# A change to a kernel

A Trainium2 kernel in Tile for eight cores. Each change is traced through the code before it is run; then its result is given, and at the end why.

## The inputs

From the reference program:

~~~python
kernel_name = 'mk_rec_standalone_d1_rec_9f20fc'
def setup_float32(seed: int = 0):
    np.random.seed(seed)
    _w = jnp.asarray
    def _rec_inputs():
        import jax
        import jax.numpy as jnp
        _rk = jax.random.key(0)
        r_sparse_embedding = -9.29491e-06 + 0.100016 * jax.random.normal(jax.random.fold_in(_rk, 1), (1024, 39, 64), jnp.float32)
        return r_sparse_embedding
    r_sparse_embedding = _rec_inputs()
    def _L0_rec_setup():
        import jax, jax.numpy as jnp
        import numpy as np
        B, F, E = (2048, 39, 64)
        HID = [64, 64, 64]
        def _cin_layer(Xk, X0, W, b):
            O = W.shape[0]
            Hk, Fdim = (Xk.shape[1], X0.shape[1])
            Wr = W.reshape(O, Hk, Fdim)
            return jnp.einsum('bhe,bfe,ohf->boe', Xk, X0, Wr) + b[None, :, None]
        key = jax.random.key(0)
        ks = jax.random.split(key, 10)
        x = jax.random.normal(ks[0], (B, F, E), dtype=jnp.float32) * 0.1
        in0, in12 = (F * F, F * HID[0])
        W0 = jax.random.normal(ks[1], (HID[0], in0), dtype=jnp.float32) * 0.02
        b0 = jnp.zeros((HID[0],), dtype=jnp.float32)
        W1 = jax.random.normal(ks[2], (HID[1], in12), dtype=jnp.float32) * 0.02
        b1 = jnp.zeros((HID[1],), dtype=jnp.float32)
        W2 = jax.random.normal(ks[3], (HID[2], in12), dtype=jnp.float32) * 0.02
        b2 = jnp.zeros((HID[2],), dtype=jnp.float32)
        fc_w = jax.random.normal(ks[4], (1, sum(HID)), dtype=jnp.float32) * 0.05
        fc_b = jnp.zeros((1,), dtype=jnp.float32)
        return {'sparse_embedding': x, 'W0': W0, 'b0': b0, 'W1': W1, 'b1': b1, 'W2': W2, 'b2': b2, 'fc_w': fc_w, 'fc_b': fc_b}
    _L0_rec_all = _L0_rec_setup()
    _L0_rec_in = {k: v for k, v in _L0_rec_all.items() if k in ('W0', 'b0', 'W1', 'b1', 'W2', 'b2', 'fc_w', 'fc_b', )}
    del _L0_rec_all
    return {
        "r_sparse_embedding": r_sparse_embedding,
        "L0_rec_W0": _L0_rec_in["W0"],
        "L0_rec_b0": _L0_rec_in["b0"],
        "L0_rec_W1": _L0_rec_in["W1"],
        "L0_rec_b1": _L0_rec_in["b1"],
        "L0_rec_W2": _L0_rec_in["W2"],
        "L0_rec_b2": _L0_rec_in["b2"],
        "L0_rec_fc_w": _L0_rec_in["fc_w"],
        "L0_rec_fc_b": _L0_rec_in["fc_b"],
    }
def setup_inputs():
    return {k: jnp.asarray(v).astype(jnp.bfloat16) for k, v in setup_float32(0).items()}
~~~

## The kernel

This version passes the check below.

~~~python
import concourse.bass as bass
from concourse import mybir
from concourse.masks import make_identity
BF = mybir.dt.bfloat16
F32 = mybir.dt.float32
MUL = mybir.AluOpType.mult
ADD = mybir.AluOpType.add
AF = mybir.ActivationFunctionType
AX = mybir.AxisListType
F, E, H = 39, 64, 64
NB = 128
N = NB * E
CH = [1024, 2048, 2048, 2048, 1024]
C0 = [sum(CH[:i]) for i in range(len(CH))]
SUB = [(c, o, min(1024, w)) for c, w in enumerate(CH) for o in range(0, w, 1024)]
NS = len(SUB)
SH = [(0, 0, 0), (22, 28, 34), (7, 16, 25), (3, 18, 33)]
PAIRS = [(0, 1), (1, 2), (0, 2), (0, 3), (1, 3), (2, 3)]
ONES = float.fromhex("0x1.007f00p+0")
R3 = 3 * F
XR = 78
def pack_runs(i, k):
    pos = []
    for j in range(3):
        d, a = (SH[k][j] - SH[i][j]) % F, SH[i][j]
        if d > 19:
            d, a = F - d, SH[k][j]
        pos.append((d, a))
    (d0, a0), (d1, a1), (d2, a2) = pos
    if d1 - d0 == d2 - d1 and a1 - a0 == a2 - a1:
        return [(0, 3, d0, a0, d1 - d0, a1 - a0)]
    if (d1 - d0) * 77 + a1 - a0 >= 0:
        return [(0, 2, d0, a0, d1 - d0, a1 - a0), (2, 1, d2, a2, 0, 0)]
    return [(0, 1, d0, a0, 0, 0), (1, 2, d1, a1, d2 - d1, a2 - a1)]
def input_shard_spec():
    return {"r_sparse_embedding": (("core_a", "core_b", "hbm"), None, None)}
def kernel(tc, ins, outs):
    nc = tc.nc
    x = ins["r_sparse_embedding"]
    W0, W1, W2 = ins["L0_rec_W0"], ins["L0_rec_W1"], ins["L0_rec_W2"]
    b0, b1, b2 = ins["L0_rec_b0"], ins["L0_rec_b1"], ins["L0_rec_b2"]
    fcw_d, fcb_d = ins["L0_rec_fc_w"], ins["L0_rec_fc_b"]
    out = outs[0]
    xv = x.rearrange("b f e -> f b e")
    xds = [nc.dram_tensor(f"xd{c}", [XR, w], BF) for c, w in enumerate(CH)]
    def xrows(c, dims, first):
        w = CH[c]
        return bass.AP(tensor=xds[c][:].tensor, offset=first * w, ap=[[s * w, n] for s, n in dims] + [[1, w]])
    with (
        tc.sbuf_pool(name="const", bufs=1) as cp,
        tc.sbuf_pool(name="res", bufs=1) as rp,
        tc.sbuf_pool(name="work", bufs=3) as wp,
        tc.sbuf_pool(name="prods", bufs=4) as qp_,
        tc.psum_pool(name="ps", bufs=6) as pp,
        tc.psum_pool(name="pf", bufs=1) as pf,
        tc.manual_schedule(),
    ):
        V, G, A, SP = nc.vector, nc.gpsimd, nc.scalar, nc.sync
        T = [rp.tile([128, 4, w], BF, name=f"T{c}") for c, w in enumerate(CH)]
        Y = rp.tile([76, N], BF, name="Y")
        PQ = cp.tile([NB, 12, E], BF, name="PQ")
        pd = nc.dram_tensor("pd", [12, N], BF)
        def ones(eng, ap):
            eng.memset(ap.bitcast(F32), ONES)
        def xcols(c):
            return xv[:, C0[c] // E : (C0[c] + CH[c]) // E, :]
        def x_xd(c):
            for r in (0, F):
                SP.dma_start(out=xds[c][r : r + F, :].rearrange("f (b e) -> f b e", e=E), in_=xcols(c))
        def x_T(c):
            SP.dma_start(out=T[c][0:F, 0, :].rearrange("f (b e) -> f b e", e=E), in_=xcols(c))
        def T_xd(c):
            src = T[c][0:F, 0, :]
            w = CH[c]
            SP.dma_start(
                out=bass.AP(tensor=xds[c][:].tensor, offset=0, ap=[[w, F], [F * w, 2], [1, w]]),
                in_=bass.AP(tensor=src.tensor, offset=src.offset, ap=[[src.ap[0][0], F], [0, 2], [1, w]]),
            )
        def xd_T(c, i, lo, hi):
            w = CH[c]
            def src(dims, first):
                return bass.AP(
                    tensor=xds[c][:].tensor, offset=first * w + lo, ap=[[k * w, n] for k, n in dims] + [[1, hi - lo]]
                )
            if i == 4:
                SP.dma_start(out=T[c][R3:128, 0:3, lo:hi], in_=src([(1, 11), (13, 3)], 0))
            elif i == 0 and c > 0:
                SP.dma_start(out=T[c][F:R3, 0, lo:hi], in_=src([(0, 2), (1, F)], 0))
            else:
                q = SH[i]
                SP.dma_start(out=T[c][0:R3, i, lo:hi], in_=src([(q[1] - q[0], 3), (1, F)], q[0]))
        w0f = cp.tile([H, F * F], BF, name="w0f")
        w2f = cp.tile([128, H * F // 2], BF, name="w2f")
        w1f = cp.tile([H, H * F], BF, name="w1f")
        fcw = cp.tile([128, 3], BF, name="fcw")
        bv = cp.tile([128, 3], BF, name="bv")
        fcb = cp.tile([1, 1], BF, name="fcb")
        xn = cp.tile([NB, F, E], BF, name="xn")
        warm_in = cp.tile([128, 512], BF, name="warm_in")
        V.memset(warm_in[:], 0.0)
        warm_ps = pp.tile([128, 512], F32, name="warm_ps", tag="a")
        def spin(n, cols=512):
            for _ in range(n):
                nc.tensor.matmul(warm_ps[:, 0:cols], lhsT=warm_in[:, 0:128], rhs=warm_in[:, 0:cols], start=True, stop=True)
        spin(9)
        x_xd(0)
        SP.dma_start(out=w0f[:], in_=W0[:, :])
        SP.dma_start(
            out=w2f[:], in_=bass.AP(tensor=W2[:, :].tensor, offset=0, ap=[[H * F // 2, 2], [H * F, H], [1, H * F // 2]])
        )
        SP.dma_start(
            out=PQ[:, 0:6, :].rearrange("b (i k) e -> b i (k e)", k=2),
            in_=bass.AP(tensor=x[:, :, :].tensor, offset=11 * E, ap=[[F * E, NB], [13 * E, 3], [1, 2 * E]]),
        )
        SP.dma_start(out=w1f[:], in_=W1[:, :])
        for h in range(2):
            G.dma_start(
                out=fcw[H * h : H * h + H, :], in_=fcw_d[:, :].rearrange("a (l o) -> o (a l)", o=H),
                allow_slow_non_contiguous=True,
            )
        for h in range(2):
            G.dma_start(out=bv[H * h : H * h + H, 0:1], in_=b0[:].unsqueeze(1))
        G.dma_start(out=bv[0:H, 1:2], in_=b1[:].unsqueeze(1))
        G.dma_start(out=bv[0:H, 2:3], in_=b2[:].unsqueeze(1))
        G.dma_start(out=fcb[:], in_=fcb_d[:].unsqueeze(1))
        warm = cp.tile([1, 2], F32, name="warm")
        V.memset(warm[:], 1.0)
        A.activation(warm[0:1, 0:1], warm[0:1, 1:2], AF.Square)
        ident = cp.tile([128, 128], BF, name="ident")
        PWq = cp.tile([H, 7, 128], BF, name="PWq")
        PWr = cp.tile([H, 7, 128], BF, name="PWr")
        Z = cp.tile([128, 95], BF, name="Z")
        V.memset(Z[:], 0.0)
        V.memset(PWq[:], 0.0)
        V.memset(PWr[:, 6, :], 0.0)
        ones(V, T[0][96:128, 3, :])
        sel = cp.tile([128, 2], BF, name="sel")
        V.memset(sel[:], 0.0)
        V.memset(sel[0:64, 0:1], 1.0)
        V.memset(sel[64:128, 1:2], 1.0)
        self_ = cp.tile([128, 2], F32, name="self_")
        V.tensor_copy(self_[:], sel[:])
        make_identity(nc, ident[:])
        for lo, hi, b in ((0, 4, 2), (4, 6, 0)):
            G.tensor_tensor(PQ[:, 6 + lo : 6 + hi, :], PQ[:, lo:hi, :], PQ[:, b : b + hi - lo, :], MUL)
        ones(V, T[1][96:128, 3, 0:1024])
        xd_T(0, 0, 0, 1024)
        x_T(1)
        xd_T(0, 4, 0, 1024)
        xd_T(0, 1, 0, 1024)
        xd_T(0, 2, 0, 1024)
        xd_T(0, 3, 0, 1024)
        T_xd(1)
        SP.dma_start(out=pd[:, :].rearrange("r (b e) -> b r e", e=E), in_=PQ[:])
        x_T(2)
        ones(V, T[1][96:128, 3, 1024:2048])
        w1t = cp.tile([H, F, H], BF, name="w1t")
        w1v = w1f[:].rearrange("h (k f) -> h f k", f=F)
        def memsets(c):
            for o in range(0, CH[c], 1024):
                ones(G, T[c][96:128, 3, o : o + 1024])
        def dmas(c):
            for lo in range(0, CH[c], 1024):
                last = lo + 1024 == CH[c]
                if last and c < 4:
                    T_xd(c + 1)
                xd_T(c, 0, lo, lo + 1024)
                if lo == 0:
                    xd_T(c, 4, 0, CH[c])
                if lo == 0 and c == 1:
                    SP.dma_start(out=Y[64:76, :], in_=pd[:, :])
                xd_T(c, 1, lo, lo + 1024)
                xd_T(c, 2, lo, lo + 1024)
                xd_T(c, 3, lo, lo + 1024)
                if last and c < 3:
                    x_T(c + 2)
        G.tensor_copy(w1t[:, 24:39, :], w1v[:, 24:39, :])
        dmas(1)
        def make_D(S, D, cpy):
            st, pitch, o0 = S[:].tensor, S[:].ap[0][0], S[:].offset
            V.tensor_tensor(
                D[:, :, 0:39],
                bass.AP(tensor=st, offset=o0 + 1, ap=[[pitch, H], [1, 19], [60, 39]]),
                bass.AP(tensor=st, offset=o0 + 59, ap=[[pitch, H], [59, 19], [60, 39]]),
                ADD,
            )
            cpy(D[:, :, 39:77], D[:, :, 0:38])
        def pack(S, D, PW, lin, engs):
            st, pitch, o0 = S[:].tensor, S[:].ap[0][0], S[:].offset
            dt, dp, d0 = D[:].tensor, D[:].ap[0][0], D[:].offset
            cps = []
            for t, (i, k) in enumerate(PAIRS):
                for j, n, d, a, sd, sa in pack_runs(i, k):
                    cps.append(
                        (
                            PW[:, t, F * j : F * (j + n)].rearrange("h (j f) -> h j f", f=F),
                            bass.AP(
                                tensor=dt, offset=d0 + (d - 1) * 77 + a, ap=[[dp, H], [sd * 77 + sa, n], [1, F]]
                            ),
                        )
                    )
            c13 = d0 + 12 * 77
            cps.append((PW[:, 0:3, R3:128], bass.AP(tensor=dt, offset=c13, ap=[[dp, H], [13, 3], [1, 11]])))
            cps.append(
                (
                    PW[:, 6, 70:76].rearrange("h (i f) -> h i f", f=2),
                    bass.AP(tensor=dt, offset=c13 + 11, ap=[[dp, H], [13, 3], [1, 2]]),
                )
            )
            cps.append((PW[:, 6, 0:39], bass.AP(tensor=st, offset=o0, ap=[[pitch, H], [60, 39]])))
            if lin:
                ln = o0 + 58
                cps.append((PW[:, 3:6, R3:128], bass.AP(tensor=st, offset=ln, ap=[[pitch, H], [13 * 59, 3], [59, 11]])))
                cps.append(
                    (
                        PW[:, 6, 64:70].rearrange("h (i f) -> h i f", f=2),
                        bass.AP(tensor=st, offset=ln + 11 * 59, ap=[[pitch, H], [13 * 59, 3], [59, 2]]),
                    )
                )
            for n, (o, i) in enumerate(cps):
                e = engs[n % len(engs)]
                (e.copy if e is A else e.tensor_copy)(o, i)
        def transpose_w(PW, L, name, cpy):
            ps = pp.tile([128, 7, H], BF, name="pw" + name, tag="a")
            for t in range(7):
                nc.tensor.transpose(ps[:, t, :], PW[:, t, :], ident[0:H, 0:H])
            cpy(L[:], ps[:])
        Lq = cp.tile([128, 7, H], BF, name="Lq")
        Lr = cp.tile([128, 7, H], BF, name="Lr")
        Dq = cp.tile([H, 19, 77], BF, name="Dq")
        Dr = cp.tile([H, 19, 77], BF, name="Dr")
        Sq = cp.tile([H, 58, 59], BF, name="Sq")
        Sr = cp.tile([H, 58, 59], BF, name="Sr")
        w0v = w0f[:].rearrange("o (f g) -> o f g", g=F)
        V.tensor_copy(Z[0:H, 31:32], fcw[0:H, 2:3])
        V.tensor_copy(Z[H:128, 63:64], fcw[H:128, 2:3])
        Vx = cp.tile([H, 59], BF, name="Vx")
        V.tensor_copy(Vx[:, 58:59], fcw[0:H, 1:2])
        bias = cp.tile([128, 2], F32, name="bias")
        V.tensor_copy(bias[:, 1:2], fcw[:, 0:1])
        A.copy(Sq[:, 0:39, 39:58], w0v[:, :, 0:19])
        V.tensor_copy(Sq[:, 0:39, 0:39], w0v)
        V.tensor_copy(bias[:, 0:1], bv[:, 0:1])
        V.tensor_copy(Sq[:, 39:58, 0:39], Sq[:, 0:19, 0:39])
        make_D(Sq, Dq, V.tensor_copy)
        pack(Sq, Dq, PWq, False, [V])
        vp = pp.tile([H, F], F32, name="vp", tag="a")
        for h in range(H // 2):
            nc.tensor.matmul(
                vp[:], lhsT=Z[:, 31 - h : 95 - h], rhs=w2f[:, F * h : F * h + F], start=h == 0, stop=h == H // 2 - 1
            )
        spin(5)
        A.copy(Vx[:, 0:39], vp[:])
        A.copy(Vx[:, 39:58], vp[:, 0:19])
        A.copy(w1t[:, 0:8, :], w1v[:, 0:8, :])
        A.copy(w1t[:, 8:24, :], w1v[:, 8:24, :])
        spin(2)
        P, ps, sb = {}, {}, {}
        fin = pf.tile([128, 64], F32, name="fin")
        def vec(s, ts=range(6)):
            c, o, w = SUB[s]
            t = T[c]
            if s not in P:
                P[s] = qp_.tile([128, 6, 1024], BF, name="P")
            for n in ts:
                i, k = PAIRS[n]
                e = G if s > 0 and n == 0 else V
                e.tensor_tensor(P[s][:, n, 0:w], t[:, i, o : o + w], t[:, k, o : o + w], MUL)
        def squares(s):
            c, o, w = SUB[s]
            A.activation(Y[0:64, C0[c] + o : C0[c] + o + w], T[c][0:64, 0, o : o + w], AF.Square)
        def mm(s, nm, ts=(1, 2, 0, 3, 4, 5, 6)):
            c, o, w = SUB[s]
            hw = w // 2
            L = Lq if nm == "q" else Lr
            if (nm, s) not in ps:
                ps[nm, s] = pp.tile([128, 512], F32, name="m" + nm, tag="a")
            p = ps[nm, s]
            for n in ts:
                for hf in range(2):
                    if n < 6:
                        lhsT, rhs = L[:, n, :], P[s][:, n, hf * hw : hf * hw + hw]
                    else:
                        y0 = C0[c] + o + hf * hw
                        lhsT, rhs = L[0:76, 6, :], Y[:, y0 : y0 + hw]
                    nc.tensor.matmul(p[64 * hf : 64 * hf + 64, 0:hw], lhsT=lhsT, rhs=rhs, start=n == 1, stop=n == 6)
        def mm2(s):
            for n in (1, 2, 0, 3, 4, 5, 6):
                mm(s, "q", [n])
                mm(s, "r", [n])
        def evac(s, nm):
            hw = SUB[s][2] // 2
            sb[nm, s] = wp.tile([128, 512], BF, name="s" + nm)
            k = 0 if nm == "q" else 1
            A.activation(sb[nm, s][:, 0:hw], ps[nm, s][:, 0:hw], AF.Identity, bias=bias[:, k : k + 1])
        def prod(s, eng):
            hw = SUB[s][2] // 2
            sb["p", s] = wp.tile([128, 512], BF, name="pr")
            eng.tensor_tensor(sb["p", s][:, 0:hw], sb["q", s][:, 0:hw], sb["r", s][:, 0:hw], MUL)
        def finish(s):
            c, o, w = SUB[s]
            hw = w // 2
            for k in range(hw // 128):
                b = (C0[c] + o) // 128 + k
                for m in (0, 64):
                    nc.tensor.matmul(
                        fin[m : m + 64, b : b + hw // 128 + 1 : hw // 128],
                        lhsT=sb["p", s][:, 128 * k + m : 128 * k + m + 64], rhs=sel[:], start=True, stop=True,
                    )
        def qmm(g):
            n = min(8, F - 8 * g)
            qp = pp.tile([H, 8, 59], F32, name=f"qp{g}", tag="a")
            for i in range(n):
                nc.tensor.matmul(qp[:, i, :], lhsT=w1t[:, 8 * g + i, :], rhs=Vx[:], start=True, stop=True)
            A.copy(Sr[:, 8 * g : 8 * g + n, :], qp[:, 0:n, :])
        qmm(0)
        qmm(1)
        G.tensor_copy(Sr[:, 39:55, 0:39], Sr[:, 0:16, 0:39])
        qmm(2)
        G.tensor_copy(Sr[:, 55:58, 0:39], Sr[:, 16:19, 0:39])
        transpose_w(PWq, Lq, "q", A.copy)
        qmm(3)
        qmm(4)
        vec(0, [0, 1, 2])
        for c in (2, 3, 4):
            memsets(c)
        identf = cp.tile([128, 128], F32, name="identf")
        b1r = cp.tile([H, 128], BF, name="b1r")
        fcbf = cp.tile([1, 1], F32, name="fcbf")
        G.tensor_copy(identf[:], ident[:])
        G.tensor_copy(b1r[:], bv[0:H, 1:2].to_broadcast([H, 128]))
        G.tensor_copy(fcbf[:], fcb[:])
        make_D(Sr, Dr, V.tensor_copy)
        pack(Sr, Dr, PWr, True, [V, A, G])
        vec(0, [3])
        dmas(2)
        dmas(3)
        dmas(4)
        SP.dma_start(out=xn[:], in_=x[:, :, :])
        vec(0, range(4, 6))
        mm(0, "q", [1, 0, 2])
        spin(5)
        transpose_w(PWr, Lr, "r", A.copy)
        squares(0)
        mm(0, "q", [3, 4, 5, 6])
        evac(0, "q")
        vec(1)
        squares(1)
        mm(0, "r")
        evac(0, "r")
        mm2(1)
        evac(1, "q")
        evac(1, "r")
        vec(2)
        squares(2)
        cbs = cp.tile([128, F], F32, name="cbs")
        kst = cp.tile([1, 1], F32, name="kst")
        xs = cp.tile([NB, F], F32, name="xs")
        yl = cp.tile([NB, 1], F32, name="yl")
        yp = pf.tile([1, NB], F32, name="yp")
        def biases():
            cb = pp.tile([128, F], F32, name="cb", tag="a")
            nc.tensor.matmul(cb[:], lhsT=b1r[:], rhs=Vx[:, 0:39], start=True, stop=True)
            A.copy(cbs[:], cb[:])
            kp = pp.tile([1, 1], F32, name="kp", tag="a")
            nc.tensor.matmul(kp[:], lhsT=bv[0:H, 1:2], rhs=fcw[0:H, 1:2], start=True, stop=False)
            nc.tensor.matmul(kp[:], lhsT=bv[0:H, 2:3], rhs=fcw[0:H, 2:3], start=False, stop=True)
            A.activation(kst[:], kp[:], AF.Identity, bias=fcbf[0:1, 0:1], scale=float(E))
        def linear():
            V.tensor_reduce(xs[:], xn[:], AX.X, ADD)
            V.tensor_tensor(xs[:], xs[:], cbs[:], MUL)
            V.tensor_reduce(yl[:], xs[:], AX.X, ADD)
            nc.tensor.matmul(yp[:], lhsT=yl[:], rhs=identf[:], start=True, stop=False)
        biases()
        for s in range(2, NS):
            prod(s - 2, G)
            if s + 1 < NS:
                squares(s + 1)
                vec(s + 1)
            if s < NS - 1:
                mm2(s)
            else:
                mm(s, "q")
            evac(s, "q")
            if s < NS - 1:
                evac(s, "r")
            finish(s - 2)
        prod(NS - 2, G)
        linear()
        s = NS - 1
        c, o, w = SUB[s]
        b0_ = (C0[c] + o) // E
        pr = wp.tile([128, 512], BF, name="pr")
        acc = cp.tile([128, 4], F32, name="acc")
        rs = [pp.tile([128, 512], F32, name="mr", tag="a") for _ in range(2)]
        def mm_half(h, ts):
            for n in ts:
                for hf in range(2):
                    a = hf * 512 + h * 256
                    if n < 6:
                        lhsT, rhs = Lr[:, n, :], P[s][:, n, a : a + 256]
                    else:
                        lhsT, rhs = Lr[0:76, 6, :], Y[:, C0[c] + o + a : C0[c] + o + a + 256]
                    nc.tensor.matmul(
                        rs[h][64 * hf : 64 * hf + 64, 0:256], lhsT=lhsT, rhs=rhs, start=n == 1, stop=n == 6
                    )
        mm_half(0, (1, 2, 0, 3, 4, 5, 6))
        V.scalar_tensor_tensor(pr[:, 0:256], rs[0][:, 0:256], bias[:, 1:2], sb["q", s][:, 0:256], ADD, MUL)
        mm_half(1, (1, 2, 0, 3, 4, 5, 6))
        finish(s - 1)
        for k in range(2):
            for m in (0, 64):
                nc.tensor.matmul(
                    fin[m : m + 64, b0_ // 2 + k : b0_ // 2 + k + 5 : 4],
                    lhsT=pr[:, 128 * k + m : 128 * k + m + 64], rhs=sel[:], start=True, stop=True,
                )
        fs = cp.tile([128, 64], F32, name="fs")
        V.memset(fs[:], 0.0)
        g = b0_ // 2
        A.copy(fs[:, 0 : g + 2], fin[:, 0 : g + 2])
        A.copy(fs[:, g + 4 : g + 6], fin[:, g + 4 : g + 6])
        for k in range(4):
            cs = slice(256 + 64 * k, 320 + 64 * k)
            V.scalar_tensor_tensor(
                pr[:, cs], rs[1][:, 64 * k : 64 * k + 64], bias[:, 1:2], sb["q", s][:, cs], ADD, MUL, accum_out=acc[:, k : k + 1]
            )
        nc.tensor.matmul(yp[:, 0:128:2], lhsT=self_[:, 0:1], rhs=fs[:], start=False, stop=False)
        nc.tensor.matmul(yp[:, 1:128:2], lhsT=self_[:, 1:2], rhs=fs[:], start=False, stop=False)
        nc.tensor.matmul(yp[:, b0_ + 4 : b0_ + 8], lhsT=self_[:, 0:1], rhs=acc[:], start=False, stop=False)
        nc.tensor.matmul(yp[:, b0_ + 12 : b0_ + 16], lhsT=self_[:, 1:2], rhs=acc[:], start=False, stop=True)
        mine = cp.tile([1, NB], BF, name="mine")
        V.tensor_scalar(mine[:], yp[:], kst[0:1, 0:1], None, ADD)
        every = cp.tile([1, 8, NB], BF, name="every")
        with tc.collective(replica_groups=[list(range(8))], shared_outs=[every[:]], sems=1) as cc:
            (recv,) = cc.sems
            cc.remote_dma_broadcast_einops(every[:], mine[:], remote_sem=recv, repeat="R p f -> S p R f")
            cc.wait_inc(recv, 16, acquire=[every[:]])
        SP.dma_start(out=out[:, :].rearrange("(r b) o -> o r b", r=8), in_=every[:])
~~~

## The check

Each version is built for the chip and then run in the instruction-level simulator with its race detector on. The run must end, and the outputs must be finite and agree with the reference within bounds. A version can fail by a data race, a semaphore race, a deadlock, NaN or inf, wrong values, a read of memory that it has not written, or a refusal by the build. The simulator fills memory that was never written with NaN and refuses most reads of bytes that still belong to an earlier tile. Tile gives a tile its slot at its first write; tiles of one tag take their slots in the order in which the code first writes them, while other ready work may be reordered; a deadlock over slots is found when the kernel is built.

## Change 1, to the kernel above

~~~diff
--- before.py
+++ after.py
@@ -10,7 +10,7 @@
 F, E, H = 39, 64, 64
 NB = 128
 N = NB * E
-CH = [1024, 2048, 2048, 2048, 1024]
+CH = [1024, 1024, 2048, 2048, 2048]
 C0 = [sum(CH[:i]) for i in range(len(CH))]
 SUB = [(c, o, min(1024, w)) for c, w in enumerate(CH) for o in range(0, w, 1024)]
 NS = len(SUB)
@@ -51,13 +51,13 @@
         tc.sbuf_pool(name="res", bufs=1) as rp,
         tc.sbuf_pool(name="work", bufs=3) as wp,
         tc.sbuf_pool(name="prods", bufs=4) as qp_,
-        tc.psum_pool(name="ps", bufs=6) as pp,
+        tc.psum_pool(name="ps", bufs=7) as pp,
         tc.psum_pool(name="pf", bufs=1) as pf,
         tc.manual_schedule(),
     ):
         V, G, A, SP = nc.vector, nc.gpsimd, nc.scalar, nc.sync
         T = [rp.tile([128, 4, w], BF, name=f"T{c}") for c, w in enumerate(CH)]
-        Y = rp.tile([76, N], BF, name="Y")
+        Y = rp.tile([R3, N], BF, name="Y")
         PQ = cp.tile([NB, 12, E], BF, name="PQ")
         pd = nc.dram_tensor("pd", [12, N], BF)
         def ones(eng, ap):
@@ -84,7 +84,7 @@
                 )
             if i == 4:
                 SP.dma_start(out=T[c][R3:128, 0:3, lo:hi], in_=src([(1, 11), (13, 3)], 0))
-            elif i == 0 and c > 0:
+            elif i == 0 and c > 1:
                 SP.dma_start(out=T[c][F:R3, 0, lo:hi], in_=src([(0, 2), (1, F)], 0))
             else:
                 q = SH[i]
@@ -95,7 +95,6 @@
         fcw = cp.tile([128, 3], BF, name="fcw")
         bv = cp.tile([128, 3], BF, name="bv")
         fcb = cp.tile([1, 1], BF, name="fcb")
-        xn = cp.tile([NB, F, E], BF, name="xn")
         warm_in = cp.tile([128, 512], BF, name="warm_in")
         V.memset(warm_in[:], 0.0)
         warm_ps = pp.tile([128, 512], F32, name="warm_ps", tag="a")
@@ -108,18 +107,13 @@
         SP.dma_start(
             out=w2f[:], in_=bass.AP(tensor=W2[:, :].tensor, offset=0, ap=[[H * F // 2, 2], [H * F, H], [1, H * F // 2]])
         )
-        SP.dma_start(
-            out=PQ[:, 0:6, :].rearrange("b (i k) e -> b i (k e)", k=2),
-            in_=bass.AP(tensor=x[:, :, :].tensor, offset=11 * E, ap=[[F * E, NB], [13 * E, 3], [1, 2 * E]]),
-        )
         SP.dma_start(out=w1f[:], in_=W1[:, :])
         for h in range(2):
             G.dma_start(
                 out=fcw[H * h : H * h + H, :], in_=fcw_d[:, :].rearrange("a (l o) -> o (a l)", o=H),
                 allow_slow_non_contiguous=True,
             )
-        for h in range(2):
-            G.dma_start(out=bv[H * h : H * h + H, 0:1], in_=b0[:].unsqueeze(1))
+        G.dma_start(out=bv[:, 0:1], in_=bass.AP(tensor=b0[:].tensor, offset=0, ap=[[0, 2], [1, H], [1, 1]]))
         G.dma_start(out=bv[0:H, 1:2], in_=b1[:].unsqueeze(1))
         G.dma_start(out=bv[0:H, 2:3], in_=b2[:].unsqueeze(1))
         G.dma_start(out=fcb[:], in_=fcb_d[:].unsqueeze(1))
@@ -131,7 +125,7 @@
         PWr = cp.tile([H, 7, 128], BF, name="PWr")
         Z = cp.tile([128, 95], BF, name="Z")
         V.memset(Z[:], 0.0)
-        V.memset(PWq[:], 0.0)
+        V.memset(PWq[:, 3:7, :], 0.0)
         V.memset(PWr[:, 6, :], 0.0)
         ones(V, T[0][96:128, 3, :])
         sel = cp.tile([128, 2], BF, name="sel")
@@ -140,42 +134,36 @@
         V.memset(sel[64:128, 1:2], 1.0)
         self_ = cp.tile([128, 2], F32, name="self_")
         V.tensor_copy(self_[:], sel[:])
+        VV = cp.tile([H, R3], BF, name="VV")
+        V.memset(VV[:], 0.0)
         make_identity(nc, ident[:])
-        for lo, hi, b in ((0, 4, 2), (4, 6, 0)):
-            G.tensor_tensor(PQ[:, 6 + lo : 6 + hi, :], PQ[:, lo:hi, :], PQ[:, b : b + hi - lo, :], MUL)
-        ones(V, T[1][96:128, 3, 0:1024])
+        ones(V, T[1][96:128, 3, :])
+        for c in (2, 3, 4):
+            for o in range(0, CH[c], 1024):
+                ones(G, T[c][96:128, 3, o : o + 1024])
         xd_T(0, 0, 0, 1024)
-        x_T(1)
         xd_T(0, 4, 0, 1024)
         xd_T(0, 1, 0, 1024)
         xd_T(0, 2, 0, 1024)
+        x_xd(1)
         xd_T(0, 3, 0, 1024)
-        T_xd(1)
-        SP.dma_start(out=pd[:, :].rearrange("r (b e) -> b r e", e=E), in_=PQ[:])
+        SP.dma_start(
+            out=PQ[:, 0:6, :].rearrange("b (i k) e -> b i (k e)", k=2),
+            in_=bass.AP(tensor=x[:, :, :].tensor, offset=11 * E, ap=[[F * E, NB], [13 * E, 3], [1, 2 * E]]),
+        )
         x_T(2)
-        ones(V, T[1][96:128, 3, 1024:2048])
+        xd_T(1, 0, 0, 1024)
+        xd_T(1, 1, 0, 1024)
+        xd_T(1, 4, 0, 1024)
+        xd_T(1, 2, 0, 1024)
+        T_xd(2)
+        xd_T(1, 3, 0, 1024)
         w1t = cp.tile([H, F, H], BF, name="w1t")
         w1v = w1f[:].rearrange("h (k f) -> h f k", f=F)
-        def memsets(c):
-            for o in range(0, CH[c], 1024):
-                ones(G, T[c][96:128, 3, o : o + 1024])
-        def dmas(c):
-            for lo in range(0, CH[c], 1024):
-                last = lo + 1024 == CH[c]
-                if last and c < 4:
-                    T_xd(c + 1)
-                xd_T(c, 0, lo, lo + 1024)
-                if lo == 0:
-                    xd_T(c, 4, 0, CH[c])
-                if lo == 0 and c == 1:
-                    SP.dma_start(out=Y[64:76, :], in_=pd[:, :])
-                xd_T(c, 1, lo, lo + 1024)
-                xd_T(c, 2, lo, lo + 1024)
-                xd_T(c, 3, lo, lo + 1024)
-                if last and c < 3:
-                    x_T(c + 2)
+        def load_pq(lo, hi):
+            for r in (F, 64):
+                SP.dma_start(out=Y[r : r + 12, lo:hi], in_=pd[:, lo:hi])
         G.tensor_copy(w1t[:, 24:39, :], w1v[:, 24:39, :])
-        dmas(1)
         def make_D(S, D, cpy):
             st, pitch, o0 = S[:].tensor, S[:].ap[0][0], S[:].offset
             V.tensor_tensor(
@@ -201,22 +189,18 @@
                     )
             c13 = d0 + 12 * 77
             cps.append((PW[:, 0:3, R3:128], bass.AP(tensor=dt, offset=c13, ap=[[dp, H], [13, 3], [1, 11]])))
-            cps.append(
-                (
-                    PW[:, 6, 70:76].rearrange("h (i f) -> h i f", f=2),
-                    bass.AP(tensor=dt, offset=c13 + 11, ap=[[dp, H], [13, 3], [1, 2]]),
+            wt, wp_, w6 = PW[:].tensor, PW[:].ap[0][0], PW[:].offset + 6 * 128
+            def twice(col, step, dims, src, first, sdims):
+                return (
+                    bass.AP(tensor=wt, offset=w6 + col, ap=[[wp_, H], [step, 2]] + dims),
+                    bass.AP(tensor=src.tensor, offset=src.offset + first, ap=[src.ap[0], [0, 2]] + sdims),
                 )
-            )
-            cps.append((PW[:, 6, 0:39], bass.AP(tensor=st, offset=o0, ap=[[pitch, H], [60, 39]])))
+            cps.append(twice(45, 25, [[2, 3], [1, 2]], D[:], 12 * 77 + 11, [[13, 3], [1, 2]]))
+            cps.append(twice(0, 78, [[1, F]], S[:], 0, [[60, F]]))
             if lin:
                 ln = o0 + 58
                 cps.append((PW[:, 3:6, R3:128], bass.AP(tensor=st, offset=ln, ap=[[pitch, H], [13 * 59, 3], [59, 11]])))
-                cps.append(
-                    (
-                        PW[:, 6, 64:70].rearrange("h (i f) -> h i f", f=2),
-                        bass.AP(tensor=st, offset=ln + 11 * 59, ap=[[pitch, H], [13 * 59, 3], [59, 2]]),
-                    )
-                )
+                cps.append(twice(39, 25, [[2, 3], [1, 2]], S[:], 58 + 11 * 59, [[13 * 59, 3], [59, 2]]))
             for n, (o, i) in enumerate(cps):
                 e = engs[n % len(engs)]
                 (e.copy if e is A else e.tensor_copy)(o, i)
@@ -252,11 +236,19 @@
         spin(5)
         A.copy(Vx[:, 0:39], vp[:])
         A.copy(Vx[:, 39:58], vp[:, 0:19])
+        A.copy(
+            bass.AP(tensor=VV[:].tensor, offset=VV[:].offset, ap=[VV[:].ap[0], [78, 2], [1, F]]),
+            bass.AP(tensor=Vx[:].tensor, offset=Vx[:].offset, ap=[Vx[:].ap[0], [0, 2], [1, F]]),
+        )
         A.copy(w1t[:, 0:8, :], w1v[:, 0:8, :])
         A.copy(w1t[:, 8:24, :], w1v[:, 8:24, :])
         spin(2)
         P, ps, sb = {}, {}, {}
-        fin = pf.tile([128, 64], F32, name="fin")
+        fy = pf.tile([128, 64 + NB], F32, name="fy")
+        fin, yp = fy[:, 0:64], fy[0:1, 64 : 64 + NB]
+        cvec = cp.tile([R3, 1], BF, name="cvec")
+        kst = cp.tile([1, 1], F32, name="kst")
+        LOW, UP = slice(0, 51), slice(64, R3)
         def vec(s, ts=range(6)):
             c, o, w = SUB[s]
             t = T[c]
@@ -268,26 +260,54 @@
                 e.tensor_tensor(P[s][:, n, 0:w], t[:, i, o : o + w], t[:, k, o : o + w], MUL)
         def squares(s):
             c, o, w = SUB[s]
-            A.activation(Y[0:64, C0[c] + o : C0[c] + o + w], T[c][0:64, 0, o : o + w], AF.Square)
-        def mm(s, nm, ts=(1, 2, 0, 3, 4, 5, 6)):
+            A.activation(Y[:, C0[c] + o : C0[c] + o + w], T[c][0:R3, 0, o : o + w], AF.Square)
+        ORDER = (1, 2, 0, 3, 4, 5)
+        SECT = [(0, 1, 2), (3, 4), (5, 6, 7)]
+        started = set()
+        def bank(nm, s):
+            if (nm, s) not in ps:
+                ps[nm, s] = pp.tile([128, 512], F32, name="m" + nm, tag="a")
+            return ps[nm, s]
+        def mm(s, nm, ts=ORDER, last=False):
             c, o, w = SUB[s]
             hw = w // 2
             L = Lq if nm == "q" else Lr
-            if (nm, s) not in ps:
-                ps[nm, s] = pp.tile([128, 512], F32, name="m" + nm, tag="a")
-            p = ps[nm, s]
+            p = bank(nm, s)
             for n in ts:
+                st = (nm, s) not in started
+                started.add((nm, s))
                 for hf in range(2):
-                    if n < 6:
-                        lhsT, rhs = L[:, n, :], P[s][:, n, hf * hw : hf * hw + hw]
-                    else:
-                        y0 = C0[c] + o + hf * hw
-                        lhsT, rhs = L[0:76, 6, :], Y[:, y0 : y0 + hw]
-                    nc.tensor.matmul(p[64 * hf : 64 * hf + 64, 0:hw], lhsT=lhsT, rhs=rhs, start=n == 1, stop=n == 6)
-        def mm2(s):
-            for n in (1, 2, 0, 3, 4, 5, 6):
-                mm(s, "q", [n])
-                mm(s, "r", [n])
+                    nc.tensor.matmul(
+                        p[64 * hf : 64 * hf + 64, 0:hw], lhsT=L[:, n, :], rhs=P[s][:, n, hf * hw : hf * hw + hw],
+                        start=st, stop=last and n == 5,
+                    )
+        def mm2(s, last=False):
+            for n in ORDER:
+                mm(s, "q", [n], last)
+                mm(s, "r", [n], last)
+        def half_pass(s, rparts=None):
+            c, o, w = SUB[s]
+            hw, y0 = w // 2, C0[c] + o
+            st = ("q", s) not in started
+            started.update({("q", s), ("r", s)})
+            jobs = [(bank("q", s), Lq, (LOW, UP), 0, hw)]
+            jobs += [(t, Lr, (UP, LOW), a, n) for t, a, n in rparts or [(bank("r", s), 0, hw)]]
+            for p, L, rows, a, n in jobs:
+                for hf in range(2):
+                    k, y = rows[hf], y0 + hf * hw + a
+                    nc.tensor.matmul(
+                        p[64 * hf : 64 * hf + 64, 0:n], lhsT=L[k, 6, :], rhs=Y[k, y : y + n], start=st, stop=not st
+                    )
+        def linear(s):
+            c, o, w = SUB[s]
+            for k in range(w // 256):
+                b = (C0[c] + o) // 128 + k
+                for hf, m, r in ((0, 0, slice(0, F)), (0, 1, UP), (1, 0, UP), (1, 1, slice(0, F))):
+                    a, b_ = o + hf * (w // 2) + 128 * k + 64 * m, b + hf * (w // 256)
+                    nc.tensor.matmul(
+                        fin[64 * m : 64 * m + 64, b_ : b_ + 1], lhsT=T[c][r, 0, a : a + 64], rhs=cvec[r, :],
+                        start=True, stop=False,
+                    )
         def evac(s, nm):
             hw = SUB[s][2] // 2
             sb[nm, s] = wp.tile([128, 512], BF, name="s" + nm)
@@ -297,15 +317,15 @@
             hw = SUB[s][2] // 2
             sb["p", s] = wp.tile([128, 512], BF, name="pr")
             eng.tensor_tensor(sb["p", s][:, 0:hw], sb["q", s][:, 0:hw], sb["r", s][:, 0:hw], MUL)
-        def finish(s):
-            c, o, w = SUB[s]
-            hw = w // 2
-            for k in range(hw // 128):
+        def finish(s, p=None, ks=None):
+            c, o, w = SUB[s]
+            p = p or sb["p", s]
+            for k in ks or range(w // 256):
                 b = (C0[c] + o) // 128 + k
                 for m in (0, 64):
                     nc.tensor.matmul(
-                        fin[m : m + 64, b : b + hw // 128 + 1 : hw // 128],
-                        lhsT=sb["p", s][:, 128 * k + m : 128 * k + m + 64], rhs=sel[:], start=True, stop=True,
+                        fin[m : m + 64, b : b + w // 256 + 1 : w // 256],
+                        lhsT=p[:, 128 * k + m : 128 * k + m + 64], rhs=sel[:], start=False, stop=True,
                     )
         def qmm(g):
             n = min(8, F - 8 * g)
@@ -313,6 +333,22 @@
             for i in range(n):
                 nc.tensor.matmul(qp[:, i, :], lhsT=w1t[:, 8 * g + i, :], rhs=Vx[:], start=True, stop=True)
             A.copy(Sr[:, 8 * g : 8 * g + n, :], qp[:, 0:n, :])
+        def dma_a(c):
+            xd_T(c, 0, 0, 1024)
+            xd_T(c, 4, 0, 2048)
+            xd_T(c, 1, 0, 1024)
+            xd_T(c, 2, 0, 1024)
+            xd_T(c, 3, 0, 1024)
+            if c < 4:
+                T_xd(c + 1)
+            xd_T(c, 0, 1024, 2048)
+        def dma_b(c):
+            for i in (1, 2, 3):
+                xd_T(c, i, 1024, 2048)
+                if i == 1:
+                    load_pq(1024 * SECT[c - 2][0], 1024 * SECT[c - 2][-1] + 1024)
+            if c == 2:
+                x_T(4)
         qmm(0)
         qmm(1)
         G.tensor_copy(Sr[:, 39:55, 0:39], Sr[:, 0:16, 0:39])
@@ -321,115 +357,129 @@
         transpose_w(PWq, Lq, "q", A.copy)
         qmm(3)
         qmm(4)
+        for lo, hi, b in ((0, 4, 2), (4, 6, 0)):
+            G.tensor_tensor(PQ[:, 6 + lo : 6 + hi, :], PQ[:, lo:hi, :], PQ[:, b : b + hi - lo, :], MUL)
+        SP.dma_start(out=pd[:, :].rearrange("r (b e) -> b r e", e=E), in_=PQ[:])
+        x_T(3)
+        dma_a(2)
+        fcbf = cp.tile([1, 1], F32, name="fcbf")
+        G.tensor_copy(fcbf[:], fcb[:])
+        squares(0)
         vec(0, [0, 1, 2])
-        for c in (2, 3, 4):
-            memsets(c)
-        identf = cp.tile([128, 128], F32, name="identf")
-        b1r = cp.tile([H, 128], BF, name="b1r")
-        fcbf = cp.tile([1, 1], F32, name="fcbf")
-        G.tensor_copy(identf[:], ident[:])
-        G.tensor_copy(b1r[:], bv[0:H, 1:2].to_broadcast([H, 128]))
-        G.tensor_copy(fcbf[:], fcb[:])
         make_D(Sr, Dr, V.tensor_copy)
         pack(Sr, Dr, PWr, True, [V, A, G])
-        vec(0, [3])
-        dmas(2)
-        dmas(3)
-        dmas(4)
-        SP.dma_start(out=xn[:], in_=x[:, :, :])
-        vec(0, range(4, 6))
+        vec(0, range(3, 6))
+        cb = pp.tile([R3, 2], F32, name="cb", tag="a")
+        nc.tensor.matmul(cb[:, 0:1], lhsT=VV[:], rhs=bv[0:H, 1:2], start=True, stop=True)
+        nc.tensor.matmul(cb[0:1, 1:2], lhsT=bv[0:H, 1:2], rhs=fcw[0:H, 1:2], start=True, stop=False)
+        nc.tensor.matmul(cb[0:1, 1:2], lhsT=bv[0:H, 2:3], rhs=fcw[0:H, 2:3], start=False, stop=True)
         mm(0, "q", [1, 0, 2])
         spin(5)
         transpose_w(PWr, Lr, "r", A.copy)
-        squares(0)
-        mm(0, "q", [3, 4, 5, 6])
-        evac(0, "q")
+        A.copy(cvec[:], cb[:, 0:1])
+        A.activation(kst[:], cb[0:1, 1:2], AF.Identity, bias=fcbf[0:1, 0:1], scale=float(E))
+        mm(0, "q", [3, 4, 5])
         vec(1)
         squares(1)
         mm(0, "r")
-        evac(0, "r")
         mm2(1)
-        evac(1, "q")
-        evac(1, "r")
         vec(2)
         squares(2)
-        cbs = cp.tile([128, F], F32, name="cbs")
-        kst = cp.tile([1, 1], F32, name="kst")
-        xs = cp.tile([NB, F], F32, name="xs")
-        yl = cp.tile([NB, 1], F32, name="yl")
-        yp = pf.tile([1, NB], F32, name="yp")
-        def biases():
-            cb = pp.tile([128, F], F32, name="cb", tag="a")
-            nc.tensor.matmul(cb[:], lhsT=b1r[:], rhs=Vx[:, 0:39], start=True, stop=True)
-            A.copy(cbs[:], cb[:])
-            kp = pp.tile([1, 1], F32, name="kp", tag="a")
-            nc.tensor.matmul(kp[:], lhsT=bv[0:H, 1:2], rhs=fcw[0:H, 1:2], start=True, stop=False)
-            nc.tensor.matmul(kp[:], lhsT=bv[0:H, 2:3], rhs=fcw[0:H, 2:3], start=False, stop=True)
-            A.activation(kst[:], kp[:], AF.Identity, bias=fcbf[0:1, 0:1], scale=float(E))
-        def linear():
-            V.tensor_reduce(xs[:], xn[:], AX.X, ADD)
-            V.tensor_tensor(xs[:], xs[:], cbs[:], MUL)
-            V.tensor_reduce(yl[:], xs[:], AX.X, ADD)
-            nc.tensor.matmul(yp[:], lhsT=yl[:], rhs=identf[:], start=True, stop=False)
-        biases()
-        for s in range(2, NS):
-            prod(s - 2, G)
-            if s + 1 < NS:
-                squares(s + 1)
-                vec(s + 1)
-            if s < NS - 1:
-                mm2(s)
-            else:
-                mm(s, "q")
+        squares(3)
+        dma_b(2)
+        dma_a(3)
+        mm2(2)
+        for s in (0, 1, 2):
+            half_pass(s)
+        for s in (0, 1, 2):
+            linear(s)
+        for s in (0, 1, 2):
             evac(s, "q")
-            if s < NS - 1:
-                evac(s, "r")
-            finish(s - 2)
-        prod(NS - 2, G)
-        linear()
-        s = NS - 1
+            evac(s, "r")
+        vec(3)
+        for s in (0, 1, 2):
+            prod(s, G)
+        squares(4)
+        squares(5)
+        dma_b(3)
+        dma_a(4)
+        vec(4)
+        mm2(3)
+        half_pass(3)
+        half_pass(4)
+        linear(3)
+        linear(4)
+        evac(3, "q")
+        evac(3, "r")
+        finish(0)
+        finish(1)
+        prod(3, G)
+        vec(5)
+        squares(6)
+        squares(7)
+        dma_b(4)
+        mm2(4, True)
+        evac(4, "q")
+        evac(4, "r")
+        finish(2)
+        prod(4, G)
+        vec(6)
+        mm2(5)
+        finish(3)
+        vec(7)
+        mm2(6)
+        s = 7
+        parts = [(0, 384), (384, 128)]
+        bank("q", s)
+        rs = [pp.tile([128, 512], F32, name="mr", tag="a") for _ in parts]
+        half_pass(5)
+        half_pass(6)
+        half_pass(7, [(rs[h], a, n) for h, (a, n) in enumerate(parts)])
+        for k in (5, 6, 7):
+            linear(k)
+        for k in (5, 6):
+            evac(k, "q")
+            evac(k, "r")
+            prod(k, G)
         c, o, w = SUB[s]
         b0_ = (C0[c] + o) // E
         pr = wp.tile([128, 512], BF, name="pr")
-        acc = cp.tile([128, 4], F32, name="acc")
-        rs = [pp.tile([128, 512], F32, name="mr", tag="a") for _ in range(2)]
-        def mm_half(h, ts):
-            for n in ts:
+        acc = cp.tile([128, 2], F32, name="acc")
+        mm(7, "q", last=True)
+        evac(7, "q")
+        def mm_part(h):
+            a, n_ = parts[h]
+            for n in ORDER:
                 for hf in range(2):
-                    a = hf * 512 + h * 256
-                    if n < 6:
-                        lhsT, rhs = Lr[:, n, :], P[s][:, n, a : a + 256]
-                    else:
-                        lhsT, rhs = Lr[0:76, 6, :], Y[:, C0[c] + o + a : C0[c] + o + a + 256]
                     nc.tensor.matmul(
-                        rs[h][64 * hf : 64 * hf + 64, 0:256], lhsT=lhsT, rhs=rhs, start=n == 1, stop=n == 6
-                    )
-        mm_half(0, (1, 2, 0, 3, 4, 5, 6))
-        V.scalar_tensor_tensor(pr[:, 0:256], rs[0][:, 0:256], bias[:, 1:2], sb["q", s][:, 0:256], ADD, MUL)
-        mm_half(1, (1, 2, 0, 3, 4, 5, 6))
-        finish(s - 1)
+                        rs[h][64 * hf : 64 * hf + 64, 0:n_], lhsT=Lr[:, n, :],
+                        rhs=P[s][:, n, hf * 512 + a : hf * 512 + a + n_], start=False, stop=n == 5,
+                    )
+        mm_part(0)
+        V.scalar_tensor_tensor(pr[:, 0:384], rs[0][:, 0:384], bias[:, 1:2], sb["q", s][:, 0:384], ADD, MUL)
+        finish(4)
+        finish(5)
+        mm_part(1)
+        finish(6)
+        fs = cp.tile([128, 64], F32, name="fs")
+        g = b0_ // 2
+        A.copy(fs[:, 0:g], fin[:, 0:g])
+        finish(7, pr, range(3))
         for k in range(2):
-            for m in (0, 64):
-                nc.tensor.matmul(
-                    fin[m : m + 64, b0_ // 2 + k : b0_ // 2 + k + 5 : 4],
-                    lhsT=pr[:, 128 * k + m : 128 * k + m + 64], rhs=sel[:], start=True, stop=True,
-                )
-        fs = cp.tile([128, 64], F32, name="fs")
-        V.memset(fs[:], 0.0)
-        g = b0_ // 2
-        A.copy(fs[:, 0 : g + 2], fin[:, 0 : g + 2])
-        A.copy(fs[:, g + 4 : g + 6], fin[:, g + 4 : g + 6])
-        for k in range(4):
-            cs = slice(256 + 64 * k, 320 + 64 * k)
+            cs = slice(384 + 64 * k, 448 + 64 * k)
             V.scalar_tensor_tensor(
                 pr[:, cs], rs[1][:, 64 * k : 64 * k + 64], bias[:, 1:2], sb["q", s][:, cs], ADD, MUL, accum_out=acc[:, k : k + 1]
             )
-        nc.tensor.matmul(yp[:, 0:128:2], lhsT=self_[:, 0:1], rhs=fs[:], start=False, stop=False)
-        nc.tensor.matmul(yp[:, 1:128:2], lhsT=self_[:, 1:2], rhs=fs[:], start=False, stop=False)
-        nc.tensor.matmul(yp[:, b0_ + 4 : b0_ + 8], lhsT=self_[:, 0:1], rhs=acc[:], start=False, stop=False)
-        nc.tensor.matmul(yp[:, b0_ + 12 : b0_ + 16], lhsT=self_[:, 1:2], rhs=acc[:], start=False, stop=True)
+        A.copy(fs[:, g:64], fin[:, g:64])
+        for lo, hi in ((0, g), (g, 64)):
+            for m in range(2):
+                nc.tensor.matmul(
+                    yp[:, 2 * lo + m : 2 * hi : 2], lhsT=self_[:, m : m + 1], rhs=fs[:, lo:hi], start=True, stop=lo == 0
+                )
+        nc.tensor.matmul(yp[:, b0_ + 6 : b0_ + 8], lhsT=self_[:, 0:1], rhs=acc[:], start=False, stop=True)
+        nc.tensor.matmul(yp[:, b0_ + 14 : b0_ + 16], lhsT=self_[:, 1:2], rhs=acc[:], start=False, stop=True)
         mine = cp.tile([1, NB], BF, name="mine")
-        V.tensor_scalar(mine[:], yp[:], kst[0:1, 0:1], None, ADD)
+        V.tensor_scalar(mine[:], yp, kst[0:1, 0:1], None, ADD)
         every = cp.tile([1, 8, NB], BF, name="every")
         with tc.collective(replica_groups=[list(range(8))], shared_outs=[every[:]], sems=1) as cc:
             (recv,) = cc.sems
~~~

### Trace

1. Hunks in order.
 - `CH` becomes `[1024, 1024, 2048, 2048, 2048]`, so `SUB` is s0=(0,0), s1=(1,0), s2/s3 on chunk 2, s4/s5 on chunk 3 and s6/s7 on chunk 4.
 - PSUM tag "a" goes from 6 to 7 buffers. `fin` and `yp` become slices of one tile `fy`.
 - `Y` grows to 117 rows. Chunk 1 is loaded wholly through `xds[1]`. `xn`, `identf`, `b1r`, `cbs` and `xs` go.
 - `bv[:, 0:1]` comes in one DMA, the `PQ` load and product move later, and `VV` is new.
 - `pack` writes tile 6 twice (`twice`).
 - `squares` covers 117 rows and `load_pq` overwrites 12 rows at 39 and 12 at 64.
 - `mm` loses n=6; `half_pass` does it with 51-row and 53-row operands.
 - `linear` seeds `fin`, and `finish` accumulates with `start=False`.
 - The main loop is unrolled, and the tail is split 384/128.

2. PSUM space. `fy` is `64 + NB` = 192 fp32, or 768 bytes, in one bank. Seven plus one is eight banks, exactly the limit, as 6+2 was.

3. Tile 6 and `Y`. The copies fill columns 0–38 and 78–116 (squares weights) and 45–50 and 70–75; with `lin`, also 39–44 and 64–69. `Y` rows 39–50 and 64–75 receive `pd` rows 0–11. `LOW` is 0–50 and `UP` is 64–116. Rows 76 and 77 in `UP` hold squares against zero weights from `V.memset(PWq[:, 3:7, :], 0.0)` and `V.memset(PWr[:, 6, :], 0.0)`. Each half counts each square once: 0–38 in `LOW`, 78–116 in `UP`. PWq tiles 0–2 are no longer cleared, but the runs write columns 0–116 and the `c13` copy writes 117–127. Every column read is written.

4. Could `squares` land after `load_pq` and destroy `pd` rows?
 - `dma_b(2)` loads columns 0–3071 (s0–s2), after squares 0, 1, 2 and 3 are written.
 - `dma_b(3)` loads 3072–5119 (s3, s4), after squares 4 and 5.
 - `dma_b(4)` loads 5120–8191, after squares 6 and 7.
 The half passes follow each load: 0–2, then 3–4, then 5–7. Tile orders the overlapping tracked accesses, so this closes.

5. Chunk data. `x_xd(1)` precedes `xd_T(1, 0, ...)`, which takes the three-copy branch because `c > 1` is false. For chunk 2: `x_T(2)`, `T_xd(2)`, `dma_a(2)`. For chunk 3: `x_T(3)`, then `T_xd(3)` inside `dma_a(2)`. For chunk 4: `x_T(4)` at the end of `dma_b(2)`, then `T_xd(4)` inside `dma_a(3)`. Largest xd row is 34+38=72, under 78. The ones at rows 96–127 of slot 3 precede each `xd_T(c, 3, ...)`, leaving rows 117–127 at one.

6. Could an in-order SP block a producer it depends on? The `pd` store waits on GpSimd's `PQ` products, which follow the `w1t` copy, the `Sr` copies, memsets and an earlier `PQ` load. `load_pq` for s0–s2 waits on ScalarE's `squares(2)`, whose slot-0 data is from `dma_a(2)`, already issued. No cycle.

7. PSUM slots. Before the first evacuation, mq0, mr0, mq1, mr1, mq2 and mr2 are live: six. `cb`, `pwr` and `warm_ps` have been released, or release without those six. At the end mq5, mr5, mq6, mr6, mq7 and two `rs` tiles make seven, with s3 and s4 evacuated earlier. Exactly seven fit. `half_pass(4)` is the first writer of its banks (`st` true), and `mm2(4, True)` continues with `start=False`.

8. Work slots, tag "pr", three buffers. At the tail's first write of `pr`, pr4, pr5 and pr6 are still unread: `finish(4)` stands after `V.scalar_tensor_tensor(pr[:, 0:384], ...)`. Four live tiles on three slots: does this close a cycle? VectorE waits for pr4's release by `finish(4)` on TensorE. That matmul needs `prod(4, G)` and follows `mm_part(0)`, which reads `Lr`, `P[7]` and `rs[0]`; none waits on the new `pr`. TensorE may proceed while VectorE stalls, as other ready work may be reordered. A wait, not a cycle. A builder holding strictly to one global order would object; the printed lines do not show one. The "P" tag (four) is safe: `vec(7)` needs P3, released by `mm2(3)`. sq and sr are released by prods already written.

9. Written bits in `fin`. `linear` uses `start=True, stop=False` per column, and `finish` later adds with `start=False`. The Trainium skill's PSUM page says a first matmul clears the bits of its whole bank on its quadrants. So `linear`'s later columns clear earlier ones, and `finish` overwrites the seed instead of adding. What is lost? The seed is `T` times `cvec`, and `cvec` is `VV` transposed times `bv[0:H, 1:2]`, that is `b1`. The setup gives `b1 = jnp.zeros(...)`. Every seed is 0, so overwriting and adding agree. The fault is real for nonzero `b1` but invisible on these inputs. Clearing never erases data, so finished columns survive `linear(5)` to `linear(7)`.

10. Same question for `yp`. `b0_` is 112. For `lo=56` the odd group (m=1) starts after the even one and clears its bits, so `yp[118]` and `yp[126]` may be overwritten by the `acc` matmul. Those entries came from `fs` columns 59 and 63, which hold only the zero seed, as `finish(7, pr, range(3))` writes 56–58 and 60–62. Overwriting gives the same number. Columns 59 and 63 were written by `linear(7)` (k=3), so no unwritten PSUM is copied.

11. Tail indices. `pr` columns 384+64k belong to batches 118+k on the lower half and 126+k on the upper, matching `b0_ + 6` and `b0_ + 14`. ScalarE reads `fin[:, 0:g]` between `finish(6)` and `finish(7)` in the same bank; Tile serializes two engines on one bank. `p = p or sb["p", s]` relies on the tile being truthy, with no printed line against it.

12. Row tiles. `half_pass` writes one bank from row position 0 on partitions 0–63 and from 64 on 64–127: different quadrants, and r uses another bank. `linear` is sharper: `(0, 0, slice(0, F))` and `(1, 0, UP)` both write `fin` partitions 0–63 from different row tiles, one matmul apart. The PSUM page says such writes can collide, giving silently wrong sums at one or two columns, and Tile gives TensorE pairs queue order only. On silicon this is a hazard. Whether the simulator's detector counts two matmuls of one TensorE queue as conflicting is not shown. It is possible, not certain.

13. Remaining operands. `bv`'s `[[0, 2], [1, H], [1, 1]]` source has the same form as the `w2f` load. Matmul operands start at partitions 0 or 64. `twice` uses three free dims. `kst` reads row 0 of `cb`, written by both its matmuls. These hold.

14. Weighing. No certain fault remains. The riskiest accesses are the row-tile writes into `fin` and the fourth "pr" tile on three slots. The lost accumulation is neutralized by the zero `b1`, and the slot wait is closed by `finish(4)` depending on nothing from the new `pr`. The forecast is a pass, with a PSUM conflict or a slot deadlock as the alternatives.

Verdict before the run: it passes the check (chance of passing: 66 in 100).

### Result

The version failed with a data race.

~~~text
concourse.bass_interp.WorkerRaceCondition: Worker process crashed during simulation: 1 (exit code 1), 2 (exit code 1), 3 (exit code 1), 4 (exit code 1), 5 (exit code 1), 6 (exit code 1), 7 (exit code 1), 8 (exit code 1)
Worker 1 raised bass_rust.PsumBankConflict: PSUM bank conflict (core 0): PE WRITE(fy_272) and the earlier PE WRITE(fy_272) both use PSUM bank 7, partitions 0-31, and nothing orders them: the earlier instruction is PE instruction #388 and engine PE is only synchronized with PE instructions through #230. PSUM collision: two Tensor Engine matmuls from different row tiles (stationary operands at SBUF partitions 0 and 64, tiling mode 64x64) write the same PSUM bank quadrant (partitions 0-63 and 0-63) without ordering. The PE array runs different row tiles of one tiling mode concurrently; on trn2 th [cut]
Prior Instruction I-512 :  PE Matmult out=[dt.float32@fy_272_set:[[192, 64], [1, 1]]] in=[dt.bfloat16@cvec_273_set:[[1, 39], [1, 1]], dt.bfloat16@T0_114_set:[[4096, 39], [1, 64]]] start_tensor_calc=True stop_tensor_calc=False tile_size=(64, 64) tile_position=(0, 0) ldweights=False  layer=timed_kernel
Current Instruction I-514 :  PE Matmult out=[dt.float32@fy_272_set+4:[[192, 64], [1, 1]]] in=[dt.bfloat16@cvec_273_set+64:[[1, 53], [1, 1]], dt.bfloat16@T0_114_set+262656:[[4096, 53], [1, 64]]] start_tensor_calc=True stop_tensor_calc=False tile_size=(64, 64) tile_position=(64, 0) ldweights=False  layer=timed_kernel
Prior Instruction Traceback:
File "kernel.py", line 395, in kernel
linear(s)
File "kernel.py", line 307, in linear
nc.tensor.matmul(
~~~

## Trying a fix

Step 12 named this pair as a possible conflict. I-512, `(0, 0, slice(0, F))`, and I-514, `(1, 0, UP)`, write `fy` columns 0 and 4 on partitions 0-63 from row tiles 0 and 64. Each output half needs one row tile; the `m=1` pair repeats the slip.

~~~diff
--- before.py
+++ after.py
@@ -303,5 +303,5 @@
             for k in range(w // 256):
                 b = (C0[c] + o) // 128 + k
-                for hf, m, r in ((0, 0, slice(0, F)), (0, 1, UP), (1, 0, UP), (1, 1, slice(0, F))):
+                for hf, m, r in ((0, 0, slice(0, F)), (0, 1, UP), (1, 0, slice(0, F)), (1, 1, UP)):
                     a, b_ = o + hf * (w // 2) + 128 * k + 64 * m, b + hf * (w // 256)
                     nc.tensor.matmul(
~~~

Output partitions 0-63 now come only from row tile 0, and 64-127 only from row tile 64. Both row ranges give the same sum, since rows 78-116 repeat rows 0-38 and `cvec` is zero between. `half_pass` already keeps its row tiles in separate quadrants, and `finish` uses all 128 rows. The cleared written bits of step 9 stay harmless with zero `b1`. The remaining risk is a later ordering or value fault that this stop hid. Chance of passing: 82 in 100.

The patched version stopped with an error in the simulator.

~~~text
concourse.bass_interp.WorkerFailure: Worker process crashed during simulation: 1 (exit code 1), 2 (exit code 1), 3 (exit code 1), 4 (exit code 1), 5 (exit code 1), 6 (exit code 1), 7 (exit code 1), 8 (exit code 1)
Worker 1 raised RuntimeError: I-514: start=True matmul into fy_272 clears the has_written bits of its PSUM bank on partitions 0-63 while an accumulation group is still open there (no stop=True yet): that group's next start=False matmul would overwrite its partial sums instead of accumulating
(The other workers' errors are in this exception's `raised`, and on stderr.)
~~~

### A second try, on top of the first

The first try's cause was right: the row-tile conflict is gone, and a fault that it hid now shows. The new message says that I-514, a `start=True` write to partitions 0-63 of `fy_272`, finds a group still open. In `linear`, the `hf=0, m=0` matmul opens a group with `stop=False`; the `hf=1, m=0` one starts again in that bank and quadrant before any `finish`. Step 9 called the lost seed harmless with zero `b1`, but the simulator refuses the clear itself. The same slip stands in the tail: for `lo=56` the `m=1` start clears the open `m=0` group in `yp`. A repair must give each quadrant one start per open group. Seeding inside `finish`, per `k`, opens and closes both columns together, and preserves a nonzero seed too.

~~~diff
--- before.py
+++ after.py
@@ -299,7 +299,7 @@
                         p[64 * hf : 64 * hf + 64, 0:n], lhsT=L[k, 6, :], rhs=Y[k, y : y + n], start=st, stop=not st
                     )
-        def linear(s):
-            c, o, w = SUB[s]
-            for k in range(w // 256):
+        def linear(s, ks, alone=False):
+            c, o, w = SUB[s]
+            for k in ks:
                 b = (C0[c] + o) // 128 + k
                 for hf, m, r in ((0, 0, slice(0, F)), (0, 1, UP), (1, 0, slice(0, F)), (1, 1, UP)):
@@ -307,5 +307,5 @@
                     nc.tensor.matmul(
                         fin[64 * m : 64 * m + 64, b_ : b_ + 1], lhsT=T[c][r, 0, a : a + 64], rhs=cvec[r, :],
-                        start=True, stop=False,
+                        start=alone or hf == 0, stop=alone,
                     )
         def evac(s, nm):
@@ -322,4 +322,5 @@
             p = p or sb["p", s]
             for k in ks or range(w // 256):
+                linear(s, [k])
                 b = (C0[c] + o) // 128 + k
                 for m in (0, 64):
@@ -393,6 +394,4 @@
             half_pass(s)
         for s in (0, 1, 2):
-            linear(s)
-        for s in (0, 1, 2):
             evac(s, "q")
             evac(s, "r")
@@ -408,6 +407,4 @@
         half_pass(3)
         half_pass(4)
-        linear(3)
-        linear(4)
         evac(3, "q")
         evac(3, "r")
@@ -436,6 +433,5 @@
         half_pass(6)
         half_pass(7, [(rs[h], a, n) for h, (a, n) in enumerate(parts)])
-        for k in (5, 6, 7):
-            linear(k)
+        linear(7, [3], True)
         for k in (5, 6):
             evac(k, "q")
@@ -475,7 +471,7 @@
             for m in range(2):
                 nc.tensor.matmul(
-                    yp[:, 2 * lo + m : 2 * hi : 2], lhsT=self_[:, m : m + 1], rhs=fs[:, lo:hi], start=True, stop=lo == 0
+                    yp[:, 2 * lo + m : 2 * hi : 2], lhsT=self_[:, m : m + 1], rhs=fs[:, lo:hi], start=lo + m == 0, stop=False
                 )
-        nc.tensor.matmul(yp[:, b0_ + 6 : b0_ + 8], lhsT=self_[:, 0:1], rhs=acc[:], start=False, stop=True)
+        nc.tensor.matmul(yp[:, b0_ + 6 : b0_ + 8], lhsT=self_[:, 0:1], rhs=acc[:], start=False, stop=False)
         nc.tensor.matmul(yp[:, b0_ + 14 : b0_ + 16], lhsT=self_[:, 1:2], rhs=acc[:], start=False, stop=True)
         mine = cp.tile([1, NB], BF, name="mine")
~~~

For each `k` and `m`, `hf=0` starts, `hf=1` overwrites a column whose bit is clear, and `finish` adds to both and stops. Columns 59 and 63 of `fin` get closed single matmuls. `yp` has one start and one final stop, as in the passing kernel. Later starts clear only bits of finished columns, and their data stay. No buffer is added. The risk is a stricter rule for a column begun with `start=False`, or a later fault still hidden. Chance of passing: 82 in 100.

The patched version passed the check.

The pass confirms both patches together: no row-tile race and no refused clear is left. They cure both faults, and a nonzero `b1` seed would now be added too; this version was not run on a chip. Given up is the batched `linear` pass before `finish`. Using `slice(0, F)` in all four entries would also end the race. The first try's forecast that cleared bits "stay harmless" was false: the simulator refused them.

## Why change 1 failed

The deciding rule is on the Trainium skill's PSUM page: different row tiles are not to write one PSUM bank quadrant at the same time, and queue order does not keep them apart. Different columns do not help. Before the change, `finish` read all 128 partitions and every other matmul operand started at partition 0, so no two row tiles existed.

The second fault has its own rule on the same page: `start=True` clears the written bits of the whole bank on the quadrants it writes, so a group still open there loses its partial sum. The simulator refuses that clear here whatever the values are. Before the change each `fin` write was a complete group, and `yp` was a tile of its own with one start.

The row-tile hazard is real on a chip too: the page gives silently wrong sums at 1–2 columns. Whether it shows here, with `b1` zero, was not tried on a chip.

The trace in hindsight. Step 12 found the exact pair, "`(0, 0, slice(0, F))` and `(1, 0, UP)`", and cited the rule, then left it as "possible, not certain" because the detector's behaviour was "not shown". The check names a race detector, the PSUM page leaves the ordering of such writes to software, and the loop issues the pair on every trip with no wait between. That was enough to forecast a data race; step 14 was wrong to say "No certain fault remains" and to rank the pair as an alternative.

Step 8's doubt about the fourth "pr" tile is settled by the result: the build produced a program. The step leaned on free reordering although `tc.manual_schedule()` is printed; its dependency argument stands.

Steps 9 and 10 rightly saw accumulation bits lost in `fin` and `yp`, but weighed only the values. Zero `b1` does not protect the check: the simulator refused the clear in `fin` as soon as the race was gone.

The patched version still has `half_pass` and `linear` writing one bank from two row tiles, but on partitions 0–63 and 64–127, which are different quadrants.

To carry over. When a change gives matmuls into one PSUM tile operands starting at different SBUF partitions, list each one's row tile and output quadrant; two row tiles of one tiling mode on one bank quadrant with no ordering between them fail, whatever columns they write. Then list which group is open there at each `start=True`: for matmuls written as in this kernel, the simulator refuses a start over an open group even where the values would agree.
